# Score, softmax-weight and replication matmuls widened to a full 128-row contraction, with zero padding rows and a per-batch reset of the row-max rows

A Trainium2 kernel in raw Bass, reviewed for correctness before it was run.

## The reference

~~~python
import numpy as np
import jax
import jax.numpy as jnp
def _softmax(x, axis=-1):
    return jax.nn.softmax(x, axis=axis)
def _gelu(x):
    return jax.nn.gelu(x, approximate=True)
def _silu(x):
    return jax.nn.silu(x)
def _sigmoid(x):
    return jax.nn.sigmoid(x)
def _layernorm(x, axis=-1, eps=1e-05):
    m = jnp.mean(x, axis=axis, keepdims=True)
    v = jnp.var(x, axis=axis, keepdims=True)
    return (x - m) / jnp.sqrt(v + eps)
def _scatter_add(tgt, idx, src, axis=0):
    return tgt.at[idx].add(src)
def _segment_sum(src, seg, n):
    return jax.ops.segment_sum(src, seg, n)
kernel_name = 'mk_conv_attn_hybrid_d2_conv_nchw128_r2_0b04b8'
def setup_inputs(seed: int=0):
    np.random.seed(seed)
    _w = jnp.asarray
    def _rec_inputs():
        import jax
        import jax.numpy as jnp
        _gk = jax.random.key(seed)
        x = -0.0002928 + 1 * jax.random.normal(jax.random.fold_in(_gk, 1), (8, 64, 32, 32), jnp.float32)
        return x
    x = _rec_inputs()
    def _L0_conv_setup():
        import jax, jax.numpy as jnp
        import numpy as np
        D_MODEL = 64
        D_STATE = 16
        D_CONV = 2
        EXPAND = 2
        D_INNER = EXPAND * D_MODEL
        DT_RANK = (D_MODEL + 15) // 16
        GROUPS = 4
        EPS = 1e-05
        def _causal_conv_k2(x, w, b):
            xp = jnp.pad(x, ((0, 0), (1, 0), (0, 0)))
            return xp[:, :-1] * w[:, 0] + xp[:, 1:] * w[:, 1] + b
        def _selective_scan(xc, dt, Bmat, Cmat, A, D):
            def step(h, inp):
                dt_t, B_t, C_t, x_t = inp
                dA = jnp.exp(dt_t[..., None] * A)
                dBx = dt_t[..., None] * B_t[:, None, :] * x_t[..., None]
                h = dA * h + dBx
                y = jnp.einsum('bdn,bn->bd', h, C_t)
                return (h, y)
            B_, L, Din = xc.shape
            h0 = jnp.zeros((B_, Din, A.shape[1]), dtype=xc.dtype)
            xs = (jnp.swapaxes(dt, 0, 1), jnp.swapaxes(Bmat, 0, 1), jnp.swapaxes(Cmat, 0, 1), jnp.swapaxes(xc, 0, 1))
            _, ys = jax.lax.scan(step, h0, xs)
            return jnp.swapaxes(ys, 0, 1) + xc * D
        def _mamba(x, W_in, conv_w, conv_b, W_x, W_dt, b_dt, A_log, D, W_out):
            xz = x @ W_in
            xh, z = jnp.split(xz, 2, axis=-1)
            xh = jax.nn.silu(_causal_conv_k2(xh, conv_w, conv_b))
            x_dbl = xh @ W_x
            dt_low = x_dbl[..., :DT_RANK]
            Bmat = x_dbl[..., DT_RANK:DT_RANK + D_STATE]
            Cmat = x_dbl[..., DT_RANK + D_STATE:]
            dt = jax.nn.softplus(dt_low @ W_dt + b_dt)
            A = -jnp.exp(A_log)
            y = _selective_scan(xh, dt, Bmat, Cmat, A, D)
            y = y * jax.nn.silu(z)
            return y @ W_out
        def _group_norm(x, gamma, beta):
            B_, C, H, W = x.shape
            xr = x.reshape(B_, GROUPS, -1)
            mean = xr.mean(-1, keepdims=True)
            var = xr.var(-1, keepdims=True)
            xn = ((xr - mean) * jax.lax.rsqrt(var + EPS)).reshape(B_, C, H, W)
            return xn * gamma[:, None, None] + beta[:, None, None]
        key = jax.random.key(seed)
        ks = jax.random.split(key, 12)
        s = lambda k, shape, sc=0.02: jax.random.normal(k, shape, dtype=jnp.float32) * sc
        inp = {'x_hsi': jax.random.normal(ks[0], (8, D_MODEL, 32, 32), dtype=jnp.float32), 'W_in': s(ks[1], (D_MODEL, 2 * D_INNER)), 'conv_w': s(ks[2], (D_INNER, D_CONV), 0.5), 'conv_b': s(ks[3], (D_INNER,), 0.1), 'W_x': s(ks[4], (D_INNER, DT_RANK + 2 * D_STATE)), 'W_dt': s(ks[5], (DT_RANK, D_INNER), 0.1), 'b_dt': s(ks[6], (D_INNER,), 0.1), 'A_log': jnp.log(jnp.broadcast_to(jnp.arange(1, D_STATE + 1, dtype=jnp.float32), (D_INNER, D_STATE))), 'D': jnp.ones((D_INNER,), dtype=jnp.float32), 'W_out': s(ks[7], (D_INNER, D_MODEL)), 'gn_gamma': jnp.ones((D_MODEL,), dtype=jnp.float32), 'gn_beta': jnp.zeros((D_MODEL,), dtype=jnp.float32)}
        return inp
    _L0_conv_all = _L0_conv_setup()
    _L0_conv_in = {k: v for k, v in _L0_conv_all.items() if k in ('W_in', 'conv_w', 'conv_b', 'W_x', 'W_dt', 'b_dt', 'A_log', 'D', 'W_out', 'gn_gamma', 'gn_beta')}
    del _L0_conv_all
    def _L1_attn_setup():
        import jax, jax.numpy as jnp
        import numpy as np
        B, T, C = (2048, 32, 64)
        N_HEAD = 8
        D_HEAD = C // N_HEAD
        key = jax.random.key(seed)
        k1, k2, k3 = jax.random.split(key, 3)
        x = jax.random.normal(k1, (B, T, C), dtype=jnp.float32)
        w_attn = jax.random.normal(k2, (C, 3 * C), dtype=jnp.float32) * 0.02
        w_proj = jax.random.normal(k3, (C, C), dtype=jnp.float32) * 0.02
        return {'x': x, 'w_attn': w_attn, 'w_proj': w_proj}
    _L1_attn_all = _L1_attn_setup()
    _L1_attn_in = {k: v for k, v in _L1_attn_all.items() if k in ('w_attn', 'w_proj')}
    del _L1_attn_all
    def _L1_ffn_setup():
        import jax, jax.numpy as jnp
        import numpy as np
        B, N, D, C, E, K = (8, 4096, 64, 64, 8, 2)
        key = jax.random.key(seed)
        k0, k1, k2 = jax.random.split(key, 3)
        x = jax.random.normal(k0, (B, N, D), dtype=jnp.float32)
        router_w = jax.random.normal(k1, (D, E), dtype=jnp.float32) * 0.05
        router_b = jnp.zeros((E,), dtype=jnp.float32)
        expert_w = jax.random.normal(k2, (E, D, C), dtype=jnp.float32) * (1.0 / np.sqrt(D))
        expert_b = jnp.zeros((E, C), dtype=jnp.float32)
        return {'x': x, 'router_w': router_w, 'router_b': router_b, 'expert_w': expert_w, 'expert_b': expert_b}
    _L1_ffn_all = _L1_ffn_setup()
    _L1_ffn_in = {k: v for k, v in _L1_ffn_all.items() if k in ('router_w', 'router_b', 'expert_w', 'expert_b')}
    del _L1_ffn_all
    return {'x': x, 'L0_conv_W_in': _L0_conv_in['W_in'], 'L0_conv_conv_w': _L0_conv_in['conv_w'], 'L0_conv_conv_b': _L0_conv_in['conv_b'], 'L0_conv_W_x': _L0_conv_in['W_x'], 'L0_conv_W_dt': _L0_conv_in['W_dt'], 'L0_conv_b_dt': _L0_conv_in['b_dt'], 'L0_conv_A_log': _L0_conv_in['A_log'], 'L0_conv_D': _L0_conv_in['D'], 'L0_conv_W_out': _L0_conv_in['W_out'], 'L0_conv_gn_gamma': _L0_conv_in['gn_gamma'], 'L0_conv_gn_beta': _L0_conv_in['gn_beta'], 'L1_attn_w_attn': _L1_attn_in['w_attn'], 'L1_attn_w_proj': _L1_attn_in['w_proj'], 'L1_ffn_router_w': _L1_ffn_in['router_w'], 'L1_ffn_router_b': _L1_ffn_in['router_b'], 'L1_ffn_expert_w': _L1_ffn_in['expert_w'], 'L1_ffn_expert_b': _L1_ffn_in['expert_b']}
def reference(x, L0_conv_W_in, L0_conv_conv_w, L0_conv_conv_b, L0_conv_W_x, L0_conv_W_dt, L0_conv_b_dt, L0_conv_A_log, L0_conv_D, L0_conv_W_out, L0_conv_gn_gamma, L0_conv_gn_beta, L1_attn_w_attn, L1_attn_w_proj, L1_ffn_router_w, L1_ffn_router_b, L1_ffn_expert_w, L1_ffn_expert_b):
    import jax
    import jax.numpy as jnp
    def _L0_conv_ref(x_hsi, W_in, conv_w, conv_b, W_x, W_dt, b_dt, A_log, D, W_out, gn_gamma, gn_beta):
        import jax, jax.numpy as jnp
        import numpy as np
        D_MODEL = 64
        D_STATE = 16
        D_CONV = 2
        EXPAND = 2
        D_INNER = EXPAND * D_MODEL
        DT_RANK = (D_MODEL + 15) // 16
        GROUPS = 4
        EPS = 1e-05
        def _causal_conv_k2(x, w, b):
            xp = jnp.pad(x, ((0, 0), (1, 0), (0, 0)))
            return xp[:, :-1] * w[:, 0] + xp[:, 1:] * w[:, 1] + b
        def _selective_scan(xc, dt, Bmat, Cmat, A, D):
            def step(h, inp):
                dt_t, B_t, C_t, x_t = inp
                dA = jnp.exp(dt_t[..., None] * A)
                dBx = dt_t[..., None] * B_t[:, None, :] * x_t[..., None]
                h = dA * h + dBx
                y = jnp.einsum('bdn,bn->bd', h, C_t)
                return (h, y)
            B_, L, Din = xc.shape
            h0 = jnp.zeros((B_, Din, A.shape[1]), dtype=xc.dtype)
            xs = (jnp.swapaxes(dt, 0, 1), jnp.swapaxes(Bmat, 0, 1), jnp.swapaxes(Cmat, 0, 1), jnp.swapaxes(xc, 0, 1))
            _, ys = jax.lax.scan(step, h0, xs)
            return jnp.swapaxes(ys, 0, 1) + xc * D
        def _mamba(x, W_in, conv_w, conv_b, W_x, W_dt, b_dt, A_log, D, W_out):
            xz = x @ W_in
            xh, z = jnp.split(xz, 2, axis=-1)
            xh = jax.nn.silu(_causal_conv_k2(xh, conv_w, conv_b))
            x_dbl = xh @ W_x
            dt_low = x_dbl[..., :DT_RANK]
            Bmat = x_dbl[..., DT_RANK:DT_RANK + D_STATE]
            Cmat = x_dbl[..., DT_RANK + D_STATE:]
            dt = jax.nn.softplus(dt_low @ W_dt + b_dt)
            A = -jnp.exp(A_log)
            y = _selective_scan(xh, dt, Bmat, Cmat, A, D)
            y = y * jax.nn.silu(z)
            return y @ W_out
        def _group_norm(x, gamma, beta):
            B_, C, H, W = x.shape
            xr = x.reshape(B_, GROUPS, -1)
            mean = xr.mean(-1, keepdims=True)
            var = xr.var(-1, keepdims=True)
            xn = ((xr - mean) * jax.lax.rsqrt(var + EPS)).reshape(B_, C, H, W)
            return xn * gamma[:, None, None] + beta[:, None, None]
        B_, C, H, W = x_hsi.shape
        x = jnp.transpose(x_hsi, (0, 2, 3, 1)).reshape(B_, H * W, C)
        x = _mamba(x, W_in, conv_w, conv_b, W_x, W_dt, b_dt, A_log, D, W_out)
        x = jnp.transpose(x.reshape(B_, H, W, C), (0, 3, 1, 2))
        x = jax.nn.silu(_group_norm(x, gn_gamma, gn_beta))
        return x + x_hsi
    def _L1_attn_ref(x, w_attn, w_proj):
        import jax, jax.numpy as jnp
        import numpy as np
        B, T, C = (2048, 32, 64)
        N_HEAD = 8
        D_HEAD = C // N_HEAD
        Bt, Tt, Ct = x.shape
        qkv = x @ w_attn
        q, k, v = jnp.split(qkv, 3, axis=-1)
        q = q.reshape(Bt, Tt, N_HEAD, D_HEAD)
        k = k.reshape(Bt, Tt, N_HEAD, D_HEAD)
        v = v.reshape(Bt, Tt, N_HEAD, D_HEAD)
        scale = 1.0 / jnp.sqrt(jnp.float32(D_HEAD))
        att = jnp.einsum('bqhd,bkhd->bhqk', q, k) * scale
        causal = jnp.tril(jnp.ones((Tt, Tt), dtype=bool))
        att = jnp.where(causal[None, None, :, :], att, -jnp.inf)
        att = jax.nn.softmax(att, axis=-1)
        out = jnp.einsum('bhqk,bkhd->bqhd', att, v).reshape(Bt, Tt, Ct)
        return out @ w_proj
    def _L1_ffn_ref(x, router_w, router_b, expert_w, expert_b):
        import jax, jax.numpy as jnp
        import numpy as np
        B, N, D, C, E, K = (8, 4096, 64, 64, 8, 2)
        router_probs = jax.nn.softmax(x @ router_w + router_b, axis=-1)
        top_p, top_i = jax.lax.top_k(router_probs, K)
        top_p = top_p / jnp.sum(top_p, axis=-1, keepdims=True)
        expert_out = jnp.einsum('bnd,edc->bnec', x, expert_w) + expert_b
        gathered = jnp.take_along_axis(expert_out, top_i[..., None], axis=2)
        return jnp.einsum('bnk,bnkc->bnc', top_p, gathered)
    def _gn(v, G=32, eps=1e-05):
        B_, C_, H_, W_ = v.shape
        g = v.reshape(B_, G, C_ // G, H_, W_)
        m = jnp.mean(g, axis=(2, 3, 4), keepdims=True)
        s = jnp.var(g, axis=(2, 3, 4), keepdims=True)
        return ((g - m) / jnp.sqrt(s + eps)).reshape(v.shape)
    def _ln_c(v, eps=1e-06):
        m = jnp.mean(v, axis=1, keepdims=True)
        s = jnp.var(v, axis=1, keepdims=True)
        return (v - m) / jnp.sqrt(s + eps)
    def _ln_t(v, eps=1e-05):
        m = jnp.mean(v, axis=-1, keepdims=True)
        s = jnp.var(v, axis=-1, keepdims=True)
        return (v - m) / jnp.sqrt(s + eps)
    def _to_tokens(v):
        B_, C_, H_, W_ = v.shape
        return v.reshape(B_, C_, H_ * W_).transpose(0, 2, 1)
    def _from_tokens(t, like):
        B_, C_, H_, W_ = like.shape
        return t.transpose(0, 2, 1).reshape(B_, C_, H_, W_)
    x = _L0_conv_ref(x, L0_conv_W_in, L0_conv_conv_w, L0_conv_conv_b, L0_conv_W_x, L0_conv_W_dt, L0_conv_b_dt, L0_conv_A_log, L0_conv_D, L0_conv_W_out, L0_conv_gn_gamma, L0_conv_gn_beta)
    t = _to_tokens(x)
    t = t + _L1_attn_ref(_ln_t(t), L1_attn_w_attn, L1_attn_w_proj)
    t = t + _L1_ffn_ref(_ln_t(t), L1_ffn_router_w, L1_ffn_router_b, L1_ffn_expert_w, L1_ffn_expert_b)
    x = _from_tokens(t, x)
    return x
_drawn_inputs = setup_inputs
def setup_inputs(seed=0):
    import zlib
    import numpy as np
    out = dict(_drawn_inputs(seed))
    spreads = {'L0_conv_D': (1.0, 0.2),
     'L0_conv_gn_gamma': (1.0, 0.2),
     'L0_conv_gn_beta': (0.0, 0.1),
     'L1_ffn_router_b': (0.0, 0.1),
     'L1_ffn_expert_b': (0.0, 0.1)}
    factors = {'L0_conv_W_x': 7.726,
     'L0_conv_W_dt': 30.708,
     'L0_conv_b_dt': 8.0,
     'L0_conv_A_log': 27.829,
     'L1_attn_w_attn': 2.695}
    for name, (base, spread) in spreads.items():
        noise = np.random.default_rng([zlib.crc32(name.encode()), seed]).standard_normal(out[name].shape)
        drawn = base * np.exp(spread * noise) if base else spread * noise
        out[name] = jnp.asarray(drawn.astype(out[name].dtype))
    for name, factor in factors.items():
        out[name] = (out[name] * factor).astype(out[name].dtype)
    return out
~~~

## The kernel before

This version passed the check below.

Parts that the change does not touch are left out, as marked.

~~~python
from contextlib import ExitStack
import concourse.bass as bass
from concourse import mybir
F32 = mybir.dt.float32
BF16 = mybir.dt.bfloat16
ALU = mybir.AluOpType
ACT = mybir.ActivationFunctionType
AX = mybir.AxisListType
P = 128
BANK = 512
MASKED = -1e30
GN_EPS = 1e-5
LN_EPS = 1e-5
class Batch:
    def __init__(self, register, offset):
        self.register = register
        self.offset = offset
        self.number = offset if register is None else register + offset if offset else register
        self.is_first = register is None and offset == 0
class Signal:
    def __init__(self, ctx, nc, name, per, base=0):
        self.sem = ctx.enter_context(nc.semaphore(name))
# ... lines 23 to 27 left out
def mamba_attention_moe(nc, x, W_in, conv_w, conv_b, W_x, W_dt, b_dt, A_log, D, W_out, gn_gamma, gn_beta,
                        w_attn, w_proj, router_w, router_b, expert_w, expert_b, out):
    B, C, HH, WW = x.shape
    T = HH * WW
    DI = W_in.shape[1] // 2
    R = W_dt.shape[0]
    NS = (W_x.shape[1] - R) // 2
    E = router_w.shape[1]
    H = 8
    DH = C // H
    G = 4
    CG = C // G
    TB = T // P
    NH = T // BANK
    QB = BANK // P
    CH = P // NS
    NJ = DI // CH
    NG = 4
    JG = NJ // NG
    GW = P // NG
    SCALE = float(DH) ** -0.5
    K1 = C + 32
    KQ = 9 * DH + 3
    QUAD = 4
    assert DI == P and NS * CH == P and T == NH * BANK
    xr = x.rearrange("b c h w -> b c (h w)")
    outr = out.rearrange("b c h w -> b c (h w)")
    q_parts_dram = nc.dram_tensor("q_parts_dram", (3, C, T), BF16, kind="Internal").ap()
    k_parts_dram = nc.dram_tensor("k_parts_dram", (5, C, T), BF16, kind="Internal").ap()
    t1_dram = nc.dram_tensor("t1_dram", (B, P, TB * C), F32, kind="Internal").ap()
    max_parts_dram = nc.dram_tensor("max_parts_dram", (3 * H, T), BF16, kind="Internal").ap()
    with ExitStack() as ctx:
        def sb(name, shape, dt=F32):
            return ctx.enter_context(nc.sbuf_tensor(name, shape, dt))
        ps = ctx.enter_context(nc.psum_tensor("ps", [P, 8, BANK], F32))
        def banks(n, k=1):
            return ps[:, n:n + k, :].rearrange("p a b -> p (a b)")
        w_conv = sb("w_conv", [P, DI])
        w_z = sb("w_z", [P, DI])
        conv_rows = sb("conv_rows", [P, 2 * DI])
        conv_bias = sb("conv_bias", [P, 1])
        w_x = sb("w_x", [P, R + 2 * NS])
        w_x_dt_t = sb("w_x_dt_t", [R, P])
        w_dt = sb("w_dt", [R, DI])
        w_dt_full = sb("w_dt_full", [P, DI])
        dt_bias = sb("dt_bias", [P, 1])
        w_bc = sb("w_bc", [P, 2, NS, CH])
        a_scale = sb("a_scale", [P, NJ])
        d_skip = sb("d_skip", [P, 1])
        w_out = sb("w_out", [P, C])
        gn_gamma_half = sb("gn_gamma_half", [C, 1])
        gn_beta_half = sb("gn_beta_half", [C, 1])
        group_mean = sb("group_mean", [C, G, CG])
        w_qk = sb("w_qk", [K1, 2 * C])
        w_v = sb("w_v", [K1, C])
        w_o = sb("w_o", [C, C])
        w_router = sb("w_router", [K1, E])
        w_expert = sb("w_expert", [K1, E, C])
        ident = sb("ident", [P, P])
        ident_bf = sb("ident_bf", [P, P], BF16)
        mask_q = sb("mask_q", [P, P], BF16)
        mask_k = sb("mask_k", [P, P], BF16)
        pick = sb("pick", [96, JG, NS, CH], BF16)
        fold = sb("fold", [P, JG, GW])
        state_sum = sb("state_sum", [P, CH])
        minus_half = sb("minus_half", [P, TB])
        expert_start = sb("expert_start", [P, TB, E])
        xs = sb("xs", [P, T])
        xc = sb("xc", [P, T])
        z_gate = sb("z_gate", [P, T])
        b_rep = sb("b_rep", [P, T])
        c_rep = sb("c_rep", [P, T])
        dt_rows = sb("dt_rows", [96, NG, T], BF16)
        u_rows = sb("u_rows", [96, NG, T], BF16)
        decay = sb("decay", [P, 2, T])
        drive = sb("drive", [P, 3, T])
        state = sb("state", [P, 2, T])
        read = sb("read", [P, 2 * NG, T])
        rest = decay
        z_tanh = decay[:, 0, :]
        relu = drive[:, 0, :]
        silu_h, silu_t = drive[:, 1, :], drive[:, 2, :]
        softplus_a, softplus_b = state[:, 0, :], state[:, 1, :]
        y_skip, y = state[:, 0, :], state[:, 1, :]
        dt, u = read[:, 0, :], read[:, 1, :]
        x1, rest_qk = read[0:C, 2, :], read[:, 2, :]
# ... lines 114 to 129 left out
        v_aug = sb("v_aug", [P, TB, H, GW])
        q_stack = sb("q_stack", [P, H, T], BF16)
        k_stack = sb("k_stack", [P, H, T], BF16)
        row_max = sb("row_max", [P, TB, H])
        max_rest = sb("max_rest", [P, TB, H])
        max_parts = sb("max_parts", [P, TB, 3, H], BF16)
        max_t = sb("max_t", [3 * H, T], BF16)
        probs = sb("probs", [P, 2 * QUAD, BANK])
        acc_sb = sb("acc_sb", [P, 2, BANK])
        den = sb("den", [P, TB, H])
        attn = sb("attn", [P, TB, C])
# ... lines 141 to 144 left out
        moe = sb("moe", [P, 2, E, C])
        x_out = moe[0:C, :, :, :].rearrange("p a e c -> p (a e c)")
        w_qk_by_head = z_gate[0:C, 0:2 * C]
        a_log, a_exp = z_gate[:, 2 * C:2 * C + NS], z_gate[:, 3 * C:3 * C + NS]
        chunk_of = z_gate[:, 4 * C:4 * C + NJ]
        a_spread = z_gate[:, T // 2:T // 2 + P].rearrange("p (n e) -> p n e", e=CH)
        weights_in = ctx.enter_context(nc.semaphore("weights_in"))
        masks_built = ctx.enter_context(nc.semaphore("masks_built"))
        dve_setup = ctx.enter_context(nc.semaphore("dve_setup"))
        pe_setup = ctx.enter_context(nc.semaphore("pe_setup"))
        act_setup = ctx.enter_context(nc.semaphore("act_setup"))
        pool_chain = ctx.enter_context(nc.semaphore("pool_chain"))
        LOADS = 21
        a_spread_ready = ctx.enter_context(nc.semaphore("a_spread_ready"))
        setup_dmas = [0]
        with nc.Block() as block:
            @block.sync
            def _(sp):
                sp.wait_ge(dve_setup, 5)
                def load(dst, src, strided=False):
                    sp.dma_start(dst, src, allow_slow_non_contiguous=strided).then_inc(weights_in, 16)
                    setup_dmas[0] += 1
                load(w_conv[0:C, :], W_in[:, 0:DI])
                load(w_conv[C:2 * C, :], W_in[:, 0:DI])
                load(w_z[0:C, :], W_in[:, DI:2 * DI])
                load(conv_rows[:, :], conv_w.rearrange("(a d) k -> a (d k)", a=1).to_broadcast([P, 2 * DI]))
                load(conv_bias[:, :], conv_b.rearrange("(d a) -> d a", a=1))
                load(w_x[:, :], W_x[:, :])
                load(w_x_dt_t[:, :], W_x[:, 0:R].rearrange("d r -> r d"), strided=True)
                load(w_dt[:, :], W_dt[:, :])
                load(dt_bias[:, :], b_dt.rearrange("(d a) -> d a", a=1))
                load(a_log, A_log[:, :])
                load(d_skip[:, :], D.rearrange("(d a) -> d a", a=1))
                load(w_out[:, :], W_out[:, :])
                load(gn_gamma_half[:, :], gn_gamma.rearrange("(d a) -> d a", a=1))
                load(gn_beta_half[:, :], gn_beta.rearrange("(d a) -> d a", a=1))
                load(w_qk_by_head, w_attn[:, 0:2 * C])
                load(w_v[0:C, :], w_attn[:, 2 * C:3 * C])
                load(w_o[:, :], w_proj[:, :])
                load(w_router[0:C, :], router_w[:, :])
                load(w_router[C:C + 1, :], router_b.rearrange("(a e) -> a e", a=1))
                load(w_expert[0:C, :, :], expert_w.rearrange("e d c -> d e c"))
                load(w_expert[C:C + 1, :, :], expert_b.rearrange("(a e) c -> a e c", a=1))
                assert setup_dmas[0] == LOADS
            @block.vector
            def _(dve):
                dve.memset(w_z[C:P, :], 0.0).then_inc(dve_setup, 1)
                dve.memset(w_qk[C:K1, :], 0.0).then_inc(dve_setup, 1)
                dve.memset(w_v[C:K1, :], 0.0).then_inc(dve_setup, 1)
                dve.memset(w_router[C:K1, :], 0.0).then_inc(dve_setup, 1)
                dve.memset(w_expert[C:K1, :, :], 0.0).then_inc(dve_setup, 1)
                dve.memset(xn_t[C:K1, :, :], 1.0).then_inc(dve_setup, 1)
                dve.memset(xs[C:2 * C, 0:1], 0.0).then_inc(dve_setup, 1)
                dve.memset(v_aug[:, :, :, DH:GW], 1.0).then_inc(dve_setup, 1)
                dve.memset(k_stack[64:96, :, :], 1.0).then_inc(dve_setup, 1)
                dve.memset(minus_half[:, :], -0.5).then_inc(dve_setup, 1)
                dve.memset(expert_start[:, :, :], 1.0).then_inc(dve_setup, 1)
                dve.wait_ge(dve_setup, 11)
                dve.memset(expert_start[:, :, 0:1], 0.0).then_inc(dve_setup, 1)
                dve.wait_ge(weights_in, 16 * LOADS)
                conv_k = conv_rows[:, :].rearrange("p (d k) -> p k d", k=2)
                for rows, tap in ((slice(0, C), 1), (slice(C, 2 * C), 0)):
                    dve.scalar_tensor_tensor(w_conv[rows, :], w_conv[rows, :], 0.5, conv_k[rows, tap, :],
                                             ALU.mult, ALU.mult).then_inc(dve_setup, 1)
                for t in (w_z[0:C, :], conv_bias[:, :], gn_gamma_half[:, :], gn_beta_half[:, :]):
                    dve.tensor_scalar(t, t, 0.5, None, ALU.mult).then_inc(dve_setup, 1)
                dve.tensor_copy(w_qk[0:C, :].rearrange("p (s d h) -> p s d h", s=2, d=DH),
                                w_qk_by_head.rearrange("p (s h d) -> p s d h", s=2, d=DH)).then_inc(dve_setup, 1)
                for k in range(2):
                    cols = w_x[:, R + k * NS:R + (k + 1) * NS]
                    dve.tensor_copy(w_bc[:, k, :, :], cols.unsqueeze(2).to_broadcast([P, NS, CH]))\
                       .then_inc(dve_setup, 1)
                dve.wait_ge(pe_setup, 1)
                dve.tensor_copy(w_dt_full[:, :], ps[:, 0, 0:DI]).then_inc(dve_setup, 1)
                dve.wait_ge(masks_built, 1)
                dve.wait_ge(act_setup, 1)
                dve.tensor_tensor(a_spread, a_exp.unsqueeze(2).to_broadcast([P, NS, CH]),
                                  state_sum[:, :].unsqueeze(1).to_broadcast([P, NS, CH]), ALU.mult)\
                   .then_inc(a_spread_ready, 1)
                dve.wait_ge(pe_setup, 2)
                dve.tensor_scalar(a_scale[:, :], ps[:, 1, 0:NJ], -1.0, None, ALU.mult).then_inc(dve_setup, 1)
                for q in range(JG):
                    dve.tensor_copy(fold[:, q, q * CH:(q + 1) * CH], state_sum[:, :]).then_inc(dve_setup, 1)
            @block.scalar
            def _(act):
# ... lines 230 to 232 left out
            def _(pe):
                pe.wait_ge(weights_in, 16 * LOADS)
                pe.matmul(ps[:, 0, 0:DI], w_x_dt_t[:, :], w_dt[:, :], start=True, stop=True).then_inc(pe_setup, 1)
                pe.wait_ge(a_spread_ready, 1)
                pe.matmul(ps[:, 1, 0:NJ], a_spread.rearrange("p n e -> p (n e)"), chunk_of, start=True, stop=True)\
                  .then_inc(pe_setup, 1)
            @block.gpsimd
            def _(pool):
                step = [0]
                def then(ins):
                    ins.then_inc(pool_chain, 1)
                    step[0] += 1
                    pool.wait_ge(pool_chain, step[0])
                def diagonal(tile, pattern, base, fill=1.0, op=ALU.not_equal, mult=1):
                    then(pool.affine_select(out=tile, in_=tile, pattern=pattern, compare_op=op, fill=fill,
                                            base=base, channel_multiplier=mult))
# ... lines 249 to 267 left out
                then(pool.memset(group_mean[:, :, :], 1.0 / CG))
                diagonal(group_mean[:, :, :], [[-CG, G], [0, CG]], 0, 0.0, ALU.is_ge)
                diagonal(group_mean[:, :, :], [[CG, G], [0, CG]], CG - 1, 0.0, ALU.is_ge, -1)
        def signal(name, per, base=0):
            return Signal(ctx, nc, name, per, base)
        SCORE_STEPS = [(i, h, 2 if i < QB else 1) for quad in range(H // QUAD) for i in range(TB)
                       for h in range(quad * QUAD, (quad + 1) * QUAD, 2 if i < QB else 1)]
        NSCORE = len(SCORE_STEPS)
        GROUPS = [(quad, half) for quad in range(H // QUAD) for half in range(NH)]
        KEY_STEPS = [(n, quad, half, j) for n, (quad, half) in enumerate(GROUPS) for j in range(QB * (half + 1))]
        NKEY = len(KEY_STEPS)
        LAST_STEP = [max(s for s, ks in enumerate(KEY_STEPS) if ks[0] == n) for n in range(len(GROUPS))]
        LAG = 2
        UNITS = 2 * NJ
        UNITS_IN = (2, 2, 2, 1, 0, 2, 2, 0, 2, 1, 2, 1, 1, 1, 2, 1, 0, 0, 1, 1, 2, 1, 1, 2, 0, 1, 0, 1)
        FOLDS = ((0, 0, 13), (0, 1, 13), (1, 0, 18), (1, 1, 19))
        TURNS = ((1, "attn_t", 0), (1, "attn_t", 1), (2, "proj", 0), (8, "xn_t", 0), (9, "xn_t", 1),
# ... lines 285 to 287 left out
        VARIANCE_AT, SCALE_AT, GATES_AT = 3, 6, 12
        BEFORE = len(UNITS_IN) - NKEY
        assert sum(UNITS_IN) == UNITS
        ROUNDS = [(n - BEFORE if n >= BEFORE else None, list(range(sum(UNITS_IN[:n]), sum(UNITS_IN[:n + 1]))),
                   [(kind, index) for at, kind, index in TURNS if at == n]) for n in range(len(UNITS_IN))]
        ACC = 4
        RING = (0, 1, 5, 6, 7)
        x_in = signal("x_in", 32)
        residual_in = signal("residual_in", 16)
        t1_stored = signal("t1_stored", 16)
        t1_back_in = signal("t1_back_in", 16)
        dt_rows_in = signal("dt_rows_in", 16 * 3 * NG)
        u_rows_in = signal("u_rows_in", 16 * 3 * NG)
        qk_parts_out = signal("qk_parts_out", 16 * 8)
        stacks_in = [signal(f"stacks_in_{quad}", 16 * 6) for quad in range(2)]
        max_t_out = signal("max_t_out", 16)
        max_in = signal("max_in", 16)
        out_stored = signal("out_stored", 16, base=1)
        conv_ps = signal("conv_ps", NH)
        z_ps = signal("z_ps", NH)
        dt_ps = signal("dt_ps", NH)
        bc_ps = signal("bc_ps", 2 * NH)
        dt_rep = signal("dt_rep", UNITS)
        u_rep = signal("u_rep", UNITS)
        folded = signal("folded", NH * JG)
        out_ps = signal("out_ps", NH)
        gn_ps = signal("gn_ps", 1)
# ... lines 315 to 319 left out
        max_t_ps = signal("max_t_ps", 1)
        weights_ps = signal("weights_ps", QUAD * NKEY)
        values_added = signal("values_added", NKEY)
        heads_t_ps = signal("heads_t_ps", len(GROUPS))
# ... lines 324 to 384 left out
        held = {name: ctx.enter_context(nc.semaphore(f"held_{name}")) for name in ("pe", "dve", "sp")}
# ... lines 386 to 390 left out
        def halves(n):
            return slice(n * BANK, (n + 1) * BANK)
        def tokens(i):
            return slice(i * P, (i + 1) * P)
        def tokens_by_channels(bank):
            return banks(bank).rearrange("p (i c) -> p i c", c=C)
        def pipeline(engine, program):
# ... lines 398 to 430 left out
        with nc.Block() as block:
            @block.sync
            def _(sp):
                def program(a, c, p, b, f):
# ... lines 435 to 458 left out
                    if p:
                        sp.wait_ge(t1_copied.sem, t1_copied.at(p, 1))
                        hold(sp, "sp")
                        sp.dma_start(t1_dram[p.number, :, :], t1[:, :, :].rearrange("p i c -> p (i c)"))\
                          .then_inc(t1_stored.sem, 16)
                        if not p.is_first:
                            for quad in range(2):
                                sp.wait_ge(stacks_in[quad].sem, stacks_in[quad].at(p, 0))
                                hold(sp, "sp")
                        for r, parts in enumerate((qk_high, qk_mid, qk_low)):
# ... lines 469 to 474 left out
                    if b:
# ... lines 476 to 479 left out
                        hold(sp, "sp")
                        sp.dma_start(q_stack[KQ - 3:KQ, :, :],
                                     max_parts_dram.rearrange("(r h) t -> r h t", h=H)).then_inc(max_in.sem, 16)
                    if p:
                        sp.wait_ge(qk_parts_out.sem, qk_parts_out.at(p, 16 * 8))
                        hold(sp, "sp")
                        for quad in range(2):
                            if b:
                                last_step = LAST_STEP[NH * quad + NH - 1]
                                sp.wait_ge(weights_ps.sem, weights_ps.at(b, QUAD * (last_step + 1)))
                                hold(sp, "sp")
                            heads = slice(quad * QUAD, (quad + 1) * QUAD)
                            for shift in range(3):
                                rows = slice(3 * DH * shift, 3 * DH * (shift + 1))
                                for stack, src in ((q_stack, q_parts_dram[0:3, :, :]),
                                                   (k_stack, k_parts_dram[shift:shift + 3, :, :])):
                                    sp.dma_start(stack[rows, heads, :],
                                                 src.rearrange("a (d h) t -> (a d) h t", h=H)[:, heads, :])\
                                      .then_inc(stacks_in[quad].sem, 16)
                    if f:
                        sp.wait_ge(x_out_copied.sem, x_out_copied.at(f, NH))
                        hold(sp, "sp")
                        sp.dma_start(outr[f.number, :, :], x_out).then_inc(out_stored.sem, 16)
                pipeline(sp, program)
                sp.wait_ge(out_stored.sem, out_stored.at(Batch(None, B), 0))
            @block.gpsimd
            def _(pool):
# ... lines 507 to 511 left out
                def program(_, c, p, b, f):
# ... lines 513 to 555 left out
                    for k in range(NJ):
                        if c:
                            pool.wait_ge(scanned.sem, scanned.at(c, k + 1))
                            if k >= 2 * NG:
                                pool.wait_ge(folded.sem, folded.at(c, NH * (k // NG - 1)))
                            pool.tensor_tensor(read[:, k % (2 * NG), :], state[:, k % 2, :], c_rep[:, :], ALU.mult)\
                                .then_inc(read_out.sem, 1)
# ... lines 563 to 566 left out
            def _(act):
                def program(_, c, p, b, f):
# ... lines 569 to 661 left out
                    def copy_sums(n):
# ... lines 663 to 665 left out
                        act.copy(acc_sb[:, n % 2, :], banks(ACC)).then_inc(acc_copied.sem, 1)
                    def softmax_step(s, heads):
                        n, quad, half, j = KEY_STEPS[s]
                        w = BANK - max(0, j * P - half * BANK)
# ... lines 670 to 697 left out
            def _(dve):
                def program(_, c, p, b, f):
                    def gate_scan():
                        dve.wait_ge(folded.sem, folded.at(p, NH * JG))
                        dve.scalar_tensor_tensor(y_skip, xc[:, :], d_skip[:, :], banks(2, 2), ALU.mult, ALU.add)\
                           .then_inc(skipped.sem, 1)
# ... lines 704 to 709 left out
                    def channel_statistics():
                        dve.wait_ge(out_ps.sem, out_ps.at(p, NH))
                        for h in range(NH):
                            dve.bn_stats(gn_stats[:, h, :], ps[0:C, 2 + h, :]).then_inc(gn_chain.sem, 1)
                        dve.wait_ge(gn_chain.sem, gn_chain.at(p, 2))
                        hold(dve, "dve")
# ... lines 716 to 720 left out
                    def group_variance():
                        dve.wait_ge(gn_ps.sem, gn_ps.at(p, 1))
                        dve.tensor_copy(gn_group[:, :], ps[C:2 * C, 2, 0:2]).then_inc(gn_chain.sem, 1)
                        dve.wait_ge(gn_chain.sem, gn_chain.at(p, 5))
                        dve.scalar_tensor_tensor(gn_v[:, 3:4], mean, mean, mean_sq, ALU.mult, ALU.subtract)\
# ... lines 726 to 776 left out
                    def row_maxima(s):
# ... lines 778 to 780 left out
                        dve.tensor_reduce(row_max[:, i, h0:h0 + nh], scores[:, :, 0:P * (i + 1)], AX.X, ALU.max,
                                          negate=True).then_inc(row_maxed.sem, 1)
                    beside = (
                        (3, p, gate_scan), (5, c, convolved), (8, c, gated),
# ... lines 785 to 828 left out
                    def divide_heads(n):
# ... lines 830 to 834 left out
                        blocks, hs = slice(half * QB, (half + 1) * QB), slice(quad * QUAD, (quad + 1) * QUAD)
                        dve.reciprocal(den[:, blocks, hs], heads[:, :, :, DH]).then_inc(den_ready.sem, 1)
                        dve.wait_ge(den_ready.sem, den_ready.at(b, n + 1))
                        out_heads = attn[:, blocks, :].rearrange("p i (h d) -> p i h d", d=DH)[:, :, hs, :]
# ... lines 839 to 929 left out
            def _(pe):
                def program(_, c, p, b, f):
                    def project(weights, src, bank, h, rows=P):
                        return pe.matmul(ps[0:rows, bank + h, :], weights, src[:, halves(h)], start=True, stop=True)
                    def to_channels(src, blocks, dst):
# ... lines 935 to 942 left out
                    def fold_round(batch, q, h):
                        pe.wait_ge(read_out.sem, read_out.at(batch, NG * (q + 1)))
                        for g in range(NG):
                            k = NG * q + g
                            last = pe.matmul(ps[GW * g:GW * (g + 1), 2 + h, :], fold[:, q, :],
                                             read[:, k % (2 * NG), halves(h)], start=(q == 0), stop=(q == JG - 1))
                        last.then_inc(folded.sem, 1)
                    def last_folds(n):
                        fold_round(p, JG - 2 + n // NH, n % NH)
# ... lines 952 to 958 left out
                    def group_mean_product(_):
                        pe.wait_ge(gn_chain.sem, gn_chain.at(p, 4))
                        hold(pe, "pe")
                        pe.matmul(ps[C:2 * C, 2, 0:2], group_mean[:, :, :].rearrange("p g c -> p (g c)"), gn_mv[:, :],
                                  start=True, stop=True).then_inc(gn_ps.sem, 1)
                    def x1_to_tokens(_):
                        pe.wait_ge(x1_ready.sem, x1_ready.at(p, 1))
                        hold(pe, "pe")
                        for i in range(TB):
                            last = pe.transpose(banks(2)[:, i * C:(i + 1) * C], x1[:, tokens(i)], ident[0:C, 0:C])
                        last.then_inc(t1_ps.sem, 1)
                    def xn_to_channels(h):
                        pe.wait_ge(t1_copied.sem, t1_copied.at(p, 1))
# ... lines 972 to 991 left out
                    def c_product(h):
                        pe.wait_ge(b_copied.sem, b_copied.at(c, 1))
                        project(w_bc[:, 1, :, :].rearrange("p n e -> p (n e)"), xc, 0, h).then_inc(bc_ps.sem, 1)
                    def score_step(s):
                        i, h0, nh = SCORE_STEPS[s]
                        if s >= 2:
                            pe.wait_ge(row_maxed.sem, row_maxed.at(b, s - 1))
                        for hh in range(nh):
                            for h in range(i // QB + 1):
                                bank = 4 + 2 * (s % 2) + hh + h
                                diagonal = h == i // QB
                                w = P * (i % QB + 1) if diagonal else BANK
                                last = pe.matmul(ps[:, bank, 0:w], q_stack[0:9 * DH, h0 + hh, tokens(i)],
                                                 k_stack[0:9 * DH, h0 + hh, h * BANK:h * BANK + w],
                                                 start=True, stop=not diagonal)
                                if diagonal:
                                    last = pe.matmul(ps[:, bank, w - P:w], ident_bf[:, :], mask_q[:, :],
                                                     start=False, stop=True)
                        last.then_inc(scores_ps.sem, 1)
                    beside = (
                        ((1, 2), c, convolution), ((1, 2, 2, 3), p, last_folds), ((5, 6), c, gate_projection),
                        ((9, 10), p, out_projection), ((11, 12), c, dt_before_bias),
                        ((14,), p, group_mean_product), ((17, 18), c, b_product), ((20, 21), c, c_product),
                        ((24,), b, value_projection), ((26,), p, x1_to_tokens), ((33, 34), p, xn_to_channels),
                        ((37, 38), p, qk_projection))
                    for s in range(NSCORE):
                        for steps, batch, work in beside:
                            for n, at in enumerate(steps):
                                if at == s and batch:
                                    work(n)
                        if b:
                            if s % (NSCORE // 2) == 0:
                                quad = s // (NSCORE // 2)
                                pe.wait_ge(stacks_in[quad].sem, stacks_in[quad].at(b, 16 * 6))
                                if s == 0 and not b.is_first:
                                    pe.wait_ge(acc_copied.sem, acc_copied.at(b, 0))
                            score_step(s)
                    def turn_maxima():
                        pe.wait_ge(max_parts_ready.sem, max_parts_ready.at(b, 1))
                        for i in range(TB):
                            last = pe.transpose(banks(ACC).bitcast(BF16)[0:3 * H, tokens(i)],
                                                max_parts[:, i, :, :].rearrange("p r h -> p (r h)"), ident_bf[:, :])
                        last.then_inc(max_t_ps.sem, 1)
                    def replicate(k2, bank, rows):
                        g, q, _ = chunk(k2 // 2)
                        return pe.matmul(bank, pick[:, q, :, :].rearrange("p n e -> p (n e)"),
                                         rows[:, g, halves(k2 % 2)], start=True, stop=True)
                    places = ring_places(c, b, f)
                    users = list(places)
                    def free_bank(user):
                        place = places[user]
                        bank = RING[place % len(RING)]
                        if place >= len(RING):
                            read_by, batch, count = bank_read(users[place - len(RING)], c, b, f)
                            pe.wait_ge(read_by.sem, read_by.at(batch, count))
                        elif b and bank > ACC:
                            pe.wait_ge(row_maxed.sem, row_maxed.at(b, NSCORE))
                        return banks(bank)
                    def unit(k2):
                        if k2 == 0:
                            pe.wait_ge(dt_rows_in.sem, dt_rows_in.at(c, 16 * 3 * NG))
                            pe.wait_ge(c_copied.sem, c_copied.at(c, 1))
                        replicate(k2, free_bank(("dt", k2)), dt_rows).then_inc(dt_rep.sem, 1)
                        if k2 == 0:
                            pe.wait_ge(u_rows_in.sem, u_rows_in.at(c, 16 * 3 * NG))
                        replicate(k2, free_bank(("u", k2)), u_rows).then_inc(u_rep.sem, 1)
                    def take_turn(turn):
                        kind, n = turn
                        half_blocks = range(n * QB, (n + 1) * QB)
                        bank = free_bank(turn)
                        if turn == users[0]:
                            if not b:
                                pe.wait_ge(x_out_copied.sem, x_out_copied.at(f, 0))
                        if kind == "attn_t":
                            pe.wait_ge(attn_ready.sem, attn_ready.at(f, len(GROUPS)))
                            hold(pe, "pe")
                            to_channels(attn, half_blocks, bank).then_inc(attn_t_ps.sem, 1)
                        elif kind == "proj":
                            pe.wait_ge(attn_t_copied.sem, attn_t_copied.at(f, NH))
                            by_tokens(attn_t, w_o[:, :], bank, C).then_inc(proj_ps.sem, 1)
                        elif kind == "xn_t":
                            pe.wait_ge(xn_ready[1].sem, xn_ready[1].at(f, 1))
                            hold(pe, "pe")
                            to_channels(xn[:, 1, :, :], half_blocks, bank).then_inc(xnt_ps[1].sem, 1)
                        elif kind == "router":
                            pe.wait_ge(xnt_copied[1].sem, xnt_copied[1].at(f, NH))
                            by_tokens(xn_t[:, 1, :], w_router[:, :], bank, E).then_inc(router_ps.sem, 1)
                        elif kind == "expert":
                            pe.matmul(bank, xn_t[:, 1, tokens(n)],
                                      w_expert[:, :, :].rearrange("p e c -> p (e c)"), start=True, stop=True)\
                              .then_inc(expert_ps.sem, 1)
                        else:
                            pe.wait_ge(x2_ready.sem, x2_ready.at(f, 1))
                            hold(pe, "pe")
                            to_channels(moe_out, half_blocks, bank).then_inc(x_out_ps.sem, 1)
                    def weigh(s, heads):
                        n, quad, half, j = KEY_STEPS[s]
                        lo = max(half * BANK, j * P)
                        w = (half + 1) * BANK - lo
                        diagonal = lo == j * P
                        for hq in heads:
                            head, bank = quad * QUAD + hq, free_bank(("scores", QUAD * s + hq))
                            last = pe.matmul(bank[:, 0:w], k_stack[0:KQ, head, tokens(j)],
                                             q_stack[0:KQ, head, lo:lo + w], start=True, stop=not diagonal)
                            if diagonal:
                                last = pe.matmul(bank[:, 0:P], ident_bf[:, :], mask_k[:, :],
                                                 start=False, stop=True)
                            last.then_inc(weights_ps.sem, 1)
                    def add_values(s):
                        n, quad, half, j = KEY_STEPS[s]
                        lo = max(0, j * P - half * BANK)
                        pe.wait_ge(exped.sem, exped.at(b, QUAD * (s + 1)))
                        if n > 0 and j == 0:
                            pe.wait_ge(acc_copied.sem, acc_copied.at(b, n))
                        for hq in range(QUAD):
                            last = pe.matmul(ps[GW * hq:GW * (hq + 1), ACC, lo:BANK],
                                             v_aug[:, j, quad * QUAD + hq, :],
                                             probs[:, (QUAD * s + hq) % (2 * QUAD), 0:BANK - lo],
                                             start=(j == 0), stop=(j == QB * (half + 1) - 1))
                        last.then_inc(values_added.sem, 1)
                    def heads_to_tokens(n):
                        pe.wait_ge(acc_copied.sem, acc_copied.at(b, n + 1))
                        bank = free_bank(("heads", n))
                        for i in range(QB):
                            last = pe.transpose(bank[:, tokens(i)], acc_sb[:, n % 2, tokens(i)],
                                                ident[:, :])
                        last.then_inc(heads_t_ps.sem, 1)
                    if b:
                        pe.wait_ge(v_copied.sem, v_copied.at(b, 1))
                    for n, (s, units, turns) in enumerate(ROUNDS):
                        at_step = b and s is not None
                        if at_step:
                            if s == 0:
                                pe.wait_ge(max_in.sem, max_in.at(b, 16))
                            weigh(s, range(QUAD - 1))
                        if c and units:
                            unit(units[0])
# ... lines 1129 to 1157 left out
_INS = ["x", "L0_conv_W_in", "L0_conv_conv_w", "L0_conv_conv_b", "L0_conv_W_x", "L0_conv_W_dt", "L0_conv_b_dt",
        "L0_conv_A_log", "L0_conv_D", "L0_conv_W_out", "L0_conv_gn_gamma", "L0_conv_gn_beta", "L1_attn_w_attn",
        "L1_attn_w_proj", "L1_ffn_router_w", "L1_ffn_router_b", "L1_ffn_expert_w", "L1_ffn_expert_b"]
def kernel(**inputs):
# ... lines 1162 to 1166 left out
    for name in _INS:
        a = np.ascontiguousarray(inputs[name])
        arrays[f"in_{name}"] = a
        args.append(nc.dram_tensor(f"in_{name}", a.shape, mybir.dt.from_np(a.dtype), kind="ExternalInput").ap())
    out = nc.dram_tensor("out", inputs["x"].shape, F32, kind="ExternalOutput").ap()
# ... lines 1172 to 1175 left out
~~~

## The change

The change makes the attention-score, attention-weight and dt/u replication matmuls contract over all 128 partitions instead of 72, 75 and 96. The added rows are neutral: `q_stack` rows 64 and up, and rows 96 and up of `dt_rows` and `u_rows`, are zeroed once at setup, while the upper rows of `k_stack` hold ones. Rows 72 to 74 of `q_stack` carry the row-max parts during the weight pass, so each batch's stack load first overwrites them with zeros from a small DRAM tensor. That write is counted as a seventh DMA on `stacks_in`.

~~~diff
--- before.py
+++ after.py
@@ -54,8 +54,9 @@
     outr = out.rearrange("b c h w -> b c (h w)")
     q_parts_dram = nc.dram_tensor("q_parts_dram", (3, C, T), BF16, kind="Internal").ap()
     k_parts_dram = nc.dram_tensor("k_parts_dram", (5, C, T), BF16, kind="Internal").ap()
     t1_dram = nc.dram_tensor("t1_dram", (B, P, TB * C), F32, kind="Internal").ap()
+    zeros_dram = nc.dram_tensor("zeros_dram", (3, 4, T), BF16, kind="Internal").ap()
     max_parts_dram = nc.dram_tensor("max_parts_dram", (3 * H, T), BF16, kind="Internal").ap()
     with ExitStack() as ctx:
         def sb(name, shape, dt=F32):
             return ctx.enter_context(nc.sbuf_tensor(name, shape, dt))
@@ -86,9 +87,9 @@
         ident = sb("ident", [P, P])
         ident_bf = sb("ident_bf", [P, P], BF16)
         mask_q = sb("mask_q", [P, P], BF16)
         mask_k = sb("mask_k", [P, P], BF16)
-        pick = sb("pick", [96, JG, NS, CH], BF16)
+        pick = sb("pick", [P, JG, NS, CH], BF16)
         fold = sb("fold", [P, JG, GW])
         state_sum = sb("state_sum", [P, CH])
         minus_half = sb("minus_half", [P, TB])
         expert_start = sb("expert_start", [P, TB, E])
@@ -96,10 +97,10 @@
         xc = sb("xc", [P, T])
         z_gate = sb("z_gate", [P, T])
         b_rep = sb("b_rep", [P, T])
         c_rep = sb("c_rep", [P, T])
-        dt_rows = sb("dt_rows", [96, NG, T], BF16)
-        u_rows = sb("u_rows", [96, NG, T], BF16)
+        dt_rows = sb("dt_rows", [P, NG, T], BF16)
+        u_rows = sb("u_rows", [P, NG, T], BF16)
         decay = sb("decay", [P, 2, T])
         drive = sb("drive", [P, 3, T])
         state = sb("state", [P, 2, T])
         read = sb("read", [P, 2 * NG, T])
@@ -153,8 +154,10 @@
         dve_setup = ctx.enter_context(nc.semaphore("dve_setup"))
         pe_setup = ctx.enter_context(nc.semaphore("pe_setup"))
         act_setup = ctx.enter_context(nc.semaphore("act_setup"))
         pool_chain = ctx.enter_context(nc.semaphore("pool_chain"))
+        zeros_set = ctx.enter_context(nc.semaphore("zeros_set"))
+        zeros_out = ctx.enter_context(nc.semaphore("zeros_out"))
         LOADS = 21
         a_spread_ready = ctx.enter_context(nc.semaphore("a_spread_ready"))
         setup_dmas = [0]
         with nc.Block() as block:
@@ -185,8 +188,10 @@
                 load(w_router[C:C + 1, :], router_b.rearrange("(a e) -> a e", a=1))
                 load(w_expert[0:C, :, :], expert_w.rearrange("e d c -> d e c"))
                 load(w_expert[C:C + 1, :, :], expert_b.rearrange("(a e) c -> a e c", a=1))
                 assert setup_dmas[0] == LOADS
+                sp.wait_ge(zeros_set, 1)
+                sp.dma_start(zeros_dram[:, :, :], q_stack[64:67, 0:QUAD, :]).then_inc(zeros_out, 16)
             @block.vector
             def _(dve):
                 dve.memset(w_z[C:P, :], 0.0).then_inc(dve_setup, 1)
                 dve.memset(w_qk[C:K1, :], 0.0).then_inc(dve_setup, 1)
@@ -195,13 +200,16 @@
                 dve.memset(w_expert[C:K1, :, :], 0.0).then_inc(dve_setup, 1)
                 dve.memset(xn_t[C:K1, :, :], 1.0).then_inc(dve_setup, 1)
                 dve.memset(xs[C:2 * C, 0:1], 0.0).then_inc(dve_setup, 1)
                 dve.memset(v_aug[:, :, :, DH:GW], 1.0).then_inc(dve_setup, 1)
-                dve.memset(k_stack[64:96, :, :], 1.0).then_inc(dve_setup, 1)
+                dve.memset(k_stack[64:P, :, :], 1.0).then_inc(dve_setup, 1)
                 dve.memset(minus_half[:, :], -0.5).then_inc(dve_setup, 1)
                 dve.memset(expert_start[:, :, :], 1.0).then_inc(dve_setup, 1)
                 dve.wait_ge(dve_setup, 11)
                 dve.memset(expert_start[:, :, 0:1], 0.0).then_inc(dve_setup, 1)
+                dve.memset(q_stack[64:P, :, :], 0.0).then_inc(zeros_set, 1)
+                dve.memset(dt_rows[96:P, :, :], 0.0).then_inc(zeros_set, 1)
+                dve.memset(u_rows[96:P, :, :], 0.0).then_inc(zeros_set, 1)
                 dve.wait_ge(weights_in, 16 * LOADS)
                 conv_k = conv_rows[:, :].rearrange("p (d k) -> p k d", k=2)
                 for rows, tap in ((slice(0, C), 1), (slice(C, 2 * C), 0)):
                     dve.scalar_tensor_tensor(w_conv[rows, :], w_conv[rows, :], 0.5, conv_k[rows, tap, :],
@@ -298,9 +306,9 @@
         t1_back_in = signal("t1_back_in", 16)
         dt_rows_in = signal("dt_rows_in", 16 * 3 * NG)
         u_rows_in = signal("u_rows_in", 16 * 3 * NG)
         qk_parts_out = signal("qk_parts_out", 16 * 8)
-        stacks_in = [signal(f"stacks_in_{quad}", 16 * 6) for quad in range(2)]
+        stacks_in = [signal(f"stacks_in_{quad}", 16 * 7) for quad in range(2)]
         max_t_out = signal("max_t_out", 16)
         max_in = signal("max_in", 16)
         out_stored = signal("out_stored", 16, base=1)
         conv_ps = signal("conv_ps", NH)
@@ -488,8 +496,11 @@
                                 last_step = LAST_STEP[NH * quad + NH - 1]
                                 sp.wait_ge(weights_ps.sem, weights_ps.at(b, QUAD * (last_step + 1)))
                                 hold(sp, "sp")
                             heads = slice(quad * QUAD, (quad + 1) * QUAD)
+                            sp.wait_ge(zeros_out, 16)
+                            sp.dma_start(q_stack[KQ - 3:KQ, heads, :], zeros_dram[:, :, :])\
+                              .then_inc(stacks_in[quad].sem, 16)
                             for shift in range(3):
                                 rows = slice(3 * DH * shift, 3 * DH * (shift + 1))
                                 for stack, src in ((q_stack, q_parts_dram[0:3, :, :]),
                                                    (k_stack, k_parts_dram[shift:shift + 3, :, :])):
@@ -1000,10 +1011,10 @@
                             for h in range(i // QB + 1):
                                 bank = 4 + 2 * (s % 2) + hh + h
                                 diagonal = h == i // QB
                                 w = P * (i % QB + 1) if diagonal else BANK
-                                last = pe.matmul(ps[:, bank, 0:w], q_stack[0:9 * DH, h0 + hh, tokens(i)],
-                                                 k_stack[0:9 * DH, h0 + hh, h * BANK:h * BANK + w],
+                                last = pe.matmul(ps[:, bank, 0:w], q_stack[:, h0 + hh, tokens(i)],
+                                                 k_stack[:, h0 + hh, h * BANK:h * BANK + w],
                                                  start=True, stop=not diagonal)
                                 if diagonal:
                                     last = pe.matmul(ps[:, bank, w - P:w], ident_bf[:, :], mask_q[:, :],
                                                      start=False, stop=True)
@@ -1021,9 +1032,9 @@
                                     work(n)
                         if b:
                             if s % (NSCORE // 2) == 0:
                                 quad = s // (NSCORE // 2)
-                                pe.wait_ge(stacks_in[quad].sem, stacks_in[quad].at(b, 16 * 6))
+                                pe.wait_ge(stacks_in[quad].sem, stacks_in[quad].at(b, 16 * 7))
                                 if s == 0 and not b.is_first:
                                     pe.wait_ge(acc_copied.sem, acc_copied.at(b, 0))
                             score_step(s)
                     def turn_maxima():
@@ -1090,10 +1101,10 @@
                         w = (half + 1) * BANK - lo
                         diagonal = lo == j * P
                         for hq in heads:
                             head, bank = quad * QUAD + hq, free_bank(("scores", QUAD * s + hq))
-                            last = pe.matmul(bank[:, 0:w], k_stack[0:KQ, head, tokens(j)],
-                                             q_stack[0:KQ, head, lo:lo + w], start=True, stop=not diagonal)
+                            last = pe.matmul(bank[:, 0:w], k_stack[:, head, tokens(j)],
+                                             q_stack[:, head, lo:lo + w], start=True, stop=not diagonal)
                             if diagonal:
                                 last = pe.matmul(bank[:, 0:P], ident_bf[:, :], mask_k[:, :],
                                                  start=False, stop=True)
                             last.then_inc(weights_ps.sem, 1)
~~~

## The check

The check is the build for the chip, then a run in the instruction-level simulator with its race detector on. The run must end, and the outputs must be finite and agree with the reference within bounds. The ways it can end:

A. it passes
B. a data race: two accesses to the same memory (SBUF, PSUM or DRAM) that nothing orders, a PSUM bank conflict among them
C. a semaphore race: a wait that different increments can meet, or an increment or clear that is not ordered with a wait and can change what the wait sees
D. deadlock or hang: instructions wait on each other for ever, whether the build finds the cycle, the simulator stops, or the run times out
E. NaN or inf turns up in an output or on the way
F. wrong values: finite, but they differ from the reference by more than the check allows
G. a read of memory that was never written or still holds another tile's data, or an access out of bounds
H. the build refuses the kernel: no space, an operand or instruction that the hardware rules do not allow, or a check of the builder such as low-precision accumulation
I. the chip stops the program with an error

## The review, before the run

Constants: DH = 8, H = 8, KQ = 75, QUAD = 4, T = 1024, NS = 16, CH = 8, NG = 4, JG = 4.

**Rows 72–74 of `q_stack` (highest risk).** The score matmul used to stop at row 72 and now reads these rows, which hold the previous batch's max parts.
- Reset: `sp.dma_start(q_stack[KQ - 3:KQ, heads, :], zeros_dram[:, :, :])` follows the wait for `weights_ps.at(b, QUAD * (last_step + 1))`. Every weight matmul of that quad has therefore read the old max rows.
- Old max write against reset: max DMA, `max_in`, PE wait at `s == 0`, weight matmuls, `weights_ps`, SP wait. This is ordered.
- Reset against score reads: PE waits `stacks_in[quad].at(b, 16 * 7)` at the start of each quad.
- Score reads against the next max write: the max data come from the row maxima of all score steps, then PE's later transposes in `turn_maxima`, then the trip through DRAM. The dependency passes through every score matmul.
- While quad 0 is reset, PE may still be weighing quad 1. The head slices are disjoint, as they already were for the parts loads.
- First batch: there is no `b`, and the rows already hold the setup zeros.

**Counts.** Each quad and batch issues 1 + 3 × 2 = 7 DMAs, or 112. The signal's `per` is 16 * 7 and PE's wait is 16 * 7. SP's `stacks_in[quad].at(p, 0)` scales through `per`. No next-batch DMA can fill an earlier wait, because it is issued only after that batch's weight matmuls.

**`zeros_set` and `zeros_out`.** SP waits for 1 on `zeros_set`, and the `q_stack` memset is the first of three increments, all from DVE's in-order queue. This is the same form as `sp.wait_ge(dve_setup, 5)`. The memsets precede DVE's wait on `weights_in`, and SP issues all loads before its new wait, so no cycle forms.
- The DRAM store may outlive the first block. SP waits `zeros_out` ≥ 16 before any write to `q_stack`, including rows 64–66 that the store reads. No other engine writes them.
- The old thresholds on `dve_setup` (5 and 11) stand, since the new memsets use another semaphore.

**Memsets of `dt_rows` and `u_rows`.** Nobody waits for counts 2 and 3. They rest on the boundary between the two blocks, as `pick` and `ident` from GpSimd already do. The row DMAs write rows 0–95 and do not overlap them.

**Uninitialised rows.** `q_stack` rows 64–127, `k_stack` rows 64–127 and rows 96–127 of both row tensors are all written. Loads then replace rows 64–71 of the stacks. `pick` rows 96–127 are the open point: its builder is not shown. A memset of the whole tile followed by affine selects would cover the new rows. A builder that sets each 32-row third separately would leave NaN, and NaN times zero is NaN. The declared shape changes without a matching new memset, so the builder presumably addresses the whole tile.

**Numerics.** In the score matmul rows 72–127 add 0 × 1. In the weight matmul rows 72–74 add 1 × max part and rows 75–127 add 1 × 0. In replication the upper rows of the moving operand are zero. All of these are exact.

**Legality and space.** Memsets start at partitions 64 and 96. DMA shapes match at [3, 4, 1024] bf16. The extra partitions cost no bytes per partition, because an allocation already reserves all 128. Matmul operands are 128 × 128 and 128 × ≤512, and outputs and PSUM banks are unchanged. Two more semaphores look affordable.

Least trust: the unseen initialisation of `pick` above row 95.

A 88%, B 3%, C 1%, D 1%, E 3%, F 1%, G 2%, H 1%, I 0%.

Forecast: A.

## The result

The version passed the check. It also gave the right result on a Trainium2 chip.

## Which parts matter

Each of these was run through the same check:

- the change without its part at lines 189 to 199 (from `@block.vector`) of the kernel before: deadlocked ("DeadlockException: Deadlock detected! / simulate(): machine quiescent with 60 timeline(s) still parked — deadlock: /   core 0 I-1162: parked on SemWait { wait: SyncWait { sync_type: semaphore, id: 171, ant_name: Some("skipped"), wait_mode: sem_ge_imm, wait_value: Some(2), wait_reg: None }, receive_overhead_ns: 35 }")
- the change without its part at lines 204 to 302 (from `dve.wait_ge(weights_in, 16 * LOADS)`) of the kernel before: deadlocked ("DeadlockException: Deadlock detected! / simulate(): machine quiescent with 5 timeline(s) still parked — deadlock: /   core 0 I-249: parked on SemWait { wait: SyncWait { sync_type: semaphore, id: 97, ant_name: Some("barrier_Pool_Activation_PE_DVE_SP_release"), wait_mode: sem_ge_imm, wait_value: Some(1), wait_reg: None }, receive_overhead_ns: 4 }")
- the change without its part at lines 1025 to 1095 (from `pe.wait_ge(stacks_in[quad].sem, stacks_in[quad].at(b, 16 * 6))`) of the kernel before: failed with a semaphore race ("SemaphoreRace: PE (I-8253) waits for semaphore $116 stacks_in_0 >= 96, which can be met by SP (I-368) (incremented it to 16), SP (I-369) (incremented it to 32), SP (I-370) (incremented it to 48), SP (I-371) (incremented it to 64), SP (I-372) (incremented it to 80), SP (I-373) (incremented it to 96) and also by SP (I-369) (incremented it to 32), SP (I-370) (incremented it to 48), SP (I-371) (incremented it to 64), SP (I-372) (incremented it to 80), SP (I-373) (incremented it to 96), SP (I-374) (incremented it to 112): on hardware the wait may pass after e")

## Why

**The count on `stacks_in`.** This is decided by a run. For each quad and batch SP issues one reset and six part loads, seven DMAs of 16, or 112. PE waits `stacks_in[quad].at(b, 16 * 7)`.

One part run restored the 96 in PE's wait and undid the widening of the weight matmul. It failed with a semaphore race. The message lists I-368 to I-374 as the seven increments and says 96 can be met by the first six or by the last six. In code order the reset is issued first of the seven, so the second set is the one that lacks the reset. A lower count therefore does not mean that the earlier DMAs landed.

The signal's own 16 * 7 also scales the waits of later batches. Leaving only that at 16 * 6 is not run, because the part that held it deadlocked earlier.

**The zero source.** In code order on SP, the 21 loads come first, then `sp.wait_ge(zeros_set, 1)`, then the store with `then_inc(zeros_out, 16)`, then the end of the first block. In the second block SP reaches `sp.wait_ge(zeros_out, 16)` before the stack loads.

- The run without the three memsets leaves SP at `zeros_set` with nobody to raise it. The printed waiter stands later, at `barrier_Pool_Activation_PE_DVE_SP_release`. SP, earlier in its own code, holds that barrier back. Five parked timelines fit five engines.
- The run without the SP store and the widened `k_stack` memset leaves nobody to raise `zeros_out`. By the code, SP then stops ahead of the stack loads, and PE's wait for `stacks_in` cannot be met. The printed waiter, on `skipped`, is one of 60. Its path back to SP lies partly in lines left out.

`zeros_out` also keeps the `q_stack` part loads of the last shift, which write rows 48–71, from overwriting rows 64–66 while the store reads them. Dropping only that wait is not run.

**Rows 72–74 of `q_stack`.** They hold max parts in the weight pass and are meant to be zero in the score pass. LAST_STEP is 3, 11, 15, 23, so SP waits for 48 weight matmuls for quad 0 and 96 for quad 1 before the reset. PE waits for `max_in` before its first weight matmul, so the old max write, its readers and the reset form a chain.

Leaving out the reset is not run. Since the matching `k_stack` rows are ones, stale parts would add the same amount to every key of one query. Softmax cancels such a shift as long as nothing overflows or underflows, so a wrong output would not be certain.

**The padding.** Zero times NaN is NaN, so both sides need written rows. `dve.memset(k_stack[64:P, :, :], 1.0)` covers the stationary rows of the weight pass and the moving rows of the score pass. The memset of `q_stack[64:P, :, :]` covers the other side. Keeping the old `64:96` would leave rows 96–127 unwritten. That was not seen alone, because its part deadlocked first.

The replication matmuls widen without an edited matmul line: `pick[:, q, :, :]` and `rows[:, g, ...]` follow the declared shapes. The row tiles get zeros in rows 96–127. The pass shows that `pick` holds no harmful NaN there, although its builder is left out. Any finite value would do.

**The two later memsets.** No wait names counts 2 and 3 of `zeros_set`. The first block's barrier, whose name the second run prints, stands between them and PE's reads. `zeros_set >= 1` is safe because all three increments come from DVE in order.

The evidence does not settle the reset, the score widening and each memset on its own.

## On a chip

The chip gave the right result here, so what stays open in general is timing. The Trainium skill's page on DMA bandwidth and descriptors says that a DMA's up to 16 engines finish independently and that transfers in flight on one semaphore can fill each other's counts, so a too-low wait could fail only on some chip runs. No speed figure is shown for the wider contraction.

## The review in hindsight

The forecast was right. Two steps decided it. One was the count "Each quad and batch issues 1 + 3 × 2 = 7 DMAs, or 112", matched against both the signal and PE's wait; the run with 96 shows how exact that must be. The other was following rows 72–74 from the max write through `weights_ps` to the reset.

It also accepted the wait for 1 on `zeros_set` because one in-order queue feeds it, and saw that SP's loads come before its new wait.

Its place of least trust, `pick` above row 95, was a fair doubt; the pass closes it. One small gap: it proved the reset was ordered but did not ask what stale rows would do. They shift each query's scores evenly, which softmax can hide.

## What to carry to other kernels

When a DMA is added to a group that shares a semaphore, change the per-trip total and every wait together. While they are all in flight, a wait for fewer than all of them can be met with one of them still missing; here the race detector reported a wait for six of seven. When a wait is added for a setup write, check that the increment is really issued before the waiter blocks a barrier or a later load: both runs without the signalling side deadlocked, and the printed waiter was not the wait that lacked its increment.
